# A change to a kernel

A Trainium2 kernel in raw Bass. Each change is traced through the code before it is run; then its result is given, and at the end why.

## The inputs

The reference program's inputs, by name, type and shape:

~~~text
x: float32 [16, 64, 512]
ctx_4096: float32 [16, 64, 512]
L0_attn_Wqkv: float32 [1536, 512]
L0_attn_q_ln_w: float32 [512]
L0_attn_q_ln_b: float32 [512]
L0_attn_k_ln_w: float32 [512]
L0_attn_k_ln_b: float32 [512]
L0_attn_Wout: float32 [512, 512]
L0_xattn_Wq: float32 [4096, 512]
L0_xattn_Wk: float32 [1024, 512]
L0_xattn_Wv: float32 [1024, 512]
L0_xattn_Wd: float32 [512, 4096]
L0_ffn_W_gate: float32 [512, 8]
L0_ffn_b_gate: float32 [8]
L0_ffn_W_e: float32 [8, 512, 512]
L0_ffn_b_e: float32 [8, 512]
~~~

## The kernel

This version passes the check below. Parts that the changes do not touch are left out, as marked.

~~~python
from contextlib import ExitStack
import concourse.bass as bass
from concourse import mybir
F32 = mybir.dt.float32
F32R = mybir.dt.float32r
I32 = mybir.dt.int32
ALU = mybir.AluOpType
ACT = mybir.ActivationFunctionType
AX = mybir.AxisListType
P = 128
B, S, D = 16, 64, 512
TOK = B * S
NT = TOK // P
C = D // P
NH, HD = 32, 16
HPC = P // HD
G, HG, DK = 8, 4, 128
HALF = TOK // 2
TH = NT // 2
E = 8
# ... lines 21 to 27 stand in the diff
    def __init__(self, eng, sem, base):
        self.eng, self.sem, self.base, self.k = eng, sem, base, 0
    def link(self, ins):
        self.k += 1
        ins.then_inc(self.sem, 1)
        self.eng.wait_ge(self.sem, self.base + self.k)
def wait(eng, sem, value):
    if not isinstance(value, int) or value > 0:
        eng.wait_ge(sem, value)
def products(nc, out, lhs, rhs, start=True, stop=True):
    (lh, ll), (rh, rl) = lhs, rhs
    nc.tensor.matmul(out, ll, rh, start=start, stop=False)
    nc.tensor.matmul(out, lh, rl, start=False, stop=False)
    return nc.tensor.matmul(out, lh, rh, start=False, stop=stop)
def rsqrt(nc, chain, var, y, t):
    chain.link(nc.vector.tensor_scalar(var, var, EPS, None, ALU.add))
    chain.link(nc.vector.tensor_scalar(y.bitcast(I32), var.bitcast(I32), -0.5, RSQRT_MAGIC, ALU.mult, ALU.add))
    for _ in range(3):
        chain.link(nc.vector.tensor_tensor(t, y, y, ALU.mult))
        chain.link(nc.vector.scalar_tensor_tensor(t, t, -0.5, var, ALU.mult, ALU.mult))
        chain.link(nc.vector.scalar_tensor_tensor(y, t, 1.5, y, ALU.add, ALU.mult))
def self_attention(nc, top, x_rows, x_cols, w_qkv, w_out, ln_cols, alibi_bias, head_rows):
    with ExitStack() as ctx:
        def sb(name, shape, dt=F32):
            return ctx.enter_context(nc.sbuf_tensor(name, shape, dt))
        def split(name, shape):
            return sb(name + "_hi", shape, F32R), sb(name + "_lo", shape, F32R)
# ... lines 55 to 73 stand in the diff
        lnp = sb("lnp", [P, 4, C])
        st6 = sb("st6", [P, 2, 6])
        mv = sb("mv", [P, 2, 2])
        rstd = sb("rstd", [P, 2])
        tmp2 = sb("tmp2", [P, 2])
        mx = sb("mx", [P, NH])
        den = sb("den", [P, NH])
        def ps(name):
            return ctx.enter_context(nc.psum_tensor(name, [P, D], F32))
# ... lines 83 to 223 stand in the diff
                for c in range(C):
# ... lines 225 to 255 stand in the diff
                act.wait_ge(xt_in, 16 * n + 16)
                wait(act, qkv_done, 3 * n)
                nc.scalar.activation(xt[0][:], xt_raw[:], ACT.Copy).then_inc(xt_hi, 1)
            def affine(n):
                for j, done in ((0, q_affine), (1, k_affine)):
# ... lines 261 to 267 stand in the diff
            def spread_q(n):
                wait(act, scores_done, 4 * n)
                act.wait_ge(q_affine, n + 1)
                for b in range(2):
# ... lines 272 to 349 stand in the diff
                chain.link(last)
                nc.vector.memset(tmp2[:], 0.0)
# ... lines 352 to 357 stand in the diff
                                                   ALU.subtract, ALU.mult)
# ... lines 359 to 378 stand in the diff
                    cols = slice(b * S, (b + 1) * S)
# ... lines 380 to 392 stand in the diff
                    dve.wait_ge(scores_done, 4 * i + c + 1)
                    hs = slice(HPC * c, HPC * (c + 1))
                    nc.vector.scalar_tensor_tensor(probs[:, hs, :], SC[c % 2][:, :].rearrange("p (h k) -> p h k", k=S),
# ... lines 396 to 495 stand in the diff
        def sb(part, shape):
            return ctx.enter_context(nc.sbuf_tensor(name + part, shape, F32))
        self.st6, self.mv = sb("_st6", [P, NT, 6]), sb("_mv", [P, NT, 2])
        self.rstd, self.tmp = sb("_rstd", [P, NT]), sb("_tmp", [P, NT])
        self.step, self.normed, self.turned, self.hi, self.lo = [
            ctx.enter_context(nc.semaphore(name + part)) for part in ("_step", "_normed", "_turned", "_hi", "_lo")]
    def row(self, t):
        return self.x_tok[:, t * D:(t + 1) * D]
    def norm(self, dve):
        nc, chain = self.nc, Chain(dve, self.step, 0)
        for t in range(NT):
            last = nc.vector.bn_stats(self.st6[:, t, :], self.row(t))
        chain.link(last)
        for t in range(NT):
            last = nc.vector.bn_aggr(self.mv[:, t, :], self.st6[:, t, :])
        chain.link(last)
        rsqrt(nc, chain, self.mv[:, :, 1], self.rstd[:], self.tmp[:])
        for t in range(NT):
            nc.vector.tensor_scalar(self.row(t), self.row(t), self.mv[:, t, 0:1], self.rstd[:, t:t + 1],
                                    ALU.subtract, ALU.mult).then_inc(self.normed, 1)
    def turn(self, pe):
        for t in range(NT):
            pe.wait_ge(self.normed, t + 1)
            wait(pe, self.lo, t - len(self.banks) + 1)
            for c in range(C):
                last = self.nc.tensor.transpose(self.banks[t % len(self.banks)][:, c * P:(c + 1) * P],
                                                self.row(t)[:, c * P:(c + 1) * P], self.ident[:])
# ... lines 523 to 525 left out
    def split_hi(self, act):
        for t in range(NT):
            act.wait_ge(self.turned, t + 1)
            self.nc.scalar.activation(self.xt[0][:, :, t * P:(t + 1) * P], self.bank(t), ACT.Copy).then_inc(self.hi, 1)
    def split_lo(self, dve):
        for t in range(NT):
            dve.wait_ge(self.hi, t + 1)
            self.nc.vector.tensor_tensor(self.xt[1][:, :, t * P:(t + 1) * P], self.bank(t),
                                         self.xt[0][:, :, t * P:(t + 1) * P].bitcast(F32),
                                         ALU.subtract).then_inc(self.lo, 1)
def cross_attention(nc, top, xt, ctx_cols, w_q, w_kv, w_d, causal_bias):
    with ExitStack() as ctx:
        def sb(name, shape, dt=F32):
            return ctx.enter_context(nc.sbuf_tensor(name, shape, dt))
        def split(name, shape):
            return sb(name + "_hi", shape, F32R), sb(name + "_lo", shape, F32R)
        def sem(name):
            return ctx.enter_context(nc.semaphore(name))
        x_tok, ident = top["x_tok"], top["ident"]
        raw = sb("c_raw", [P, RING, D])
        ctx_raw = sb("ctx_raw", [P, 2, D])
        ct = split("ct", [P, C, TOK])
        wq = split("wq", [P, HG, C, DK])
        wkv = split("wkv", [P, 2, C, DK])
        wd = split("wd", [P, HG, D])
        q = split("q", [P, 2 * TH, HG, S])
        k = split("k", [P, HALF])
        v = split("v", [P, 2, TH, DK])
        v_cols = sb("v_cols", [P, HALF])
        st = sb("scores_t", [P, TH, HG * S])
        probs = sb("c_probs", [P, TH, 2, 2, S])
        pt = split("c_pt", [P, 2, 2, HG * S])
        ot = split("c_ot", [P, HG, HALF])
        mask = sb("causal", [P, S])
        mx = sb("c_mx", [P, 4 * TH])
        den = sb("c_den", [P, 4 * TH])
        def ps(name):
            return ctx.enter_context(nc.psum_tensor(name, [P, D], F32))
        R = [ps("cR0"), ps("cR1")]
        SC = [ps("cS0"), ps("cS1")]
        T = [ps("cT0"), ps("cT1")]
        O = [ps("cO0"), ps("cO1")]
        nt = NormTurn(nc, ctx, "ln1", top, xt, SC + T)
        raw_in = [sem(f"c_raw_in{i}") for i in range(RING)]
# ... lines 570 to 572 left out
        w_hi, w_lo = sem("c_w_hi"), sem("c_w_lo")
        q_done, k_done, v_done, y_done = sem("q_done"), sem("k_done"), sem("v_done"), sem("c_y_done")
        q_hi, k_hi, v_hi = sem("q_hi"), sem("k_hi"), sem("v_hi")
        q_lo, k_lo, v_lo, y_added = sem("q_lo"), sem("k_lo"), sem("v_lo"), sem("c_y_added")
        vt_out, vt_done = sem("vt_out"), sem("vt_done")
        keyed, st_out = sem("c_keyed"), sem("c_st_out")
        scores_done, masked, row_max = sem("c_scores_done"), sem("c_masked"), sem("c_row_max")
        shifted, exp_done, summed = sem("c_shifted"), sem("c_exp_done"), sem("c_summed")
        inverse, probs_done = sem("c_inverse"), sem("c_probs_done")
        pt_done, pt_hi, pt_lo = sem("c_pt_done"), sem("c_pt_hi"), sem("c_pt_lo")
        pv_done, o_hi, o_lo = sem("c_pv_done"), sem("c_o_hi"), sem("c_o_lo")
        FIRST, PER = HG + 2, 2 * HG + 2
        def unit(g, j):
            return j if g is None else FIRST + PER * g + j
# ... lines 587 to 592 left out
        def _(sp):
            for n in range(2 * C):
                if n >= 2:
                    sp.wait_ge(ct_lo, n - 1)
                sp.dma_start(ctx_raw[:, n % 2, :], ctx_cols[n // 2, n % 2]).then_inc(ctx_in[n % 2], 16)
                if n == 1:
                    sp.dma_start(mask[:], causal_bias).then_inc(mask_in, 16)
                if n < FIRST:
                    if n >= RING:
                        sp.wait_ge(w_lo, n - RING + 1)
                    src = w_q[0, n] if n < HG else w_kv[0, n - HG]
                    sp.dma_start(raw[:, n % RING, :], src).then_inc(raw_in[n % RING], 16)
            def stream(g):
                for j in range(PER):
                    if j >= HG and isinstance(g, int) and g == G - 1:
                        return
                    sp.wait_ge(w_lo, unit(g, j) - RING + 1)
                    src = w_d[g, j] if j < HG else w_q[g + 1, j - HG] if j < 2 * HG else w_kv[g + 1, j - 2 * HG]
                    sp.dma_start(raw[:, slot(j)[0], :], src).then_inc(raw_in[slot(j)[0]], 16)
# ... lines 612 to 616 left out
        def _(pe):
            def project_q(p, g, hf):
                for h in range(HG):
                    pe.wait_ge(w_lo, PER * g + h + 1)
                    if h < 2:
                        if isinstance(p, int) and p == 1:
                            pe.wait_ge((k_lo, v_lo)[h], 1)
                        else:
                            wait(pe, y_added, 4 * p - 5 + h)
# ... lines 626 to 632 left out
            def project_k(p, g, hf):
                pe.wait_ge(w_lo, PER * g + HG + 1)
# ... lines 635 to 653 left out
            def scores(s):
                pe.wait_ge(q_lo, 4 * s + 4)
                pe.wait_ge(k_lo, s + 1)
                for t in range(TH):
                    wait(pe, st_out, 4 * s + t - 1)
                    last = products(nc, SC[t % 2][:, :], [a[:, t * P:(t + 1) * P] for a in k],
                                    [a[:, 2 * t:2 * t + 2, :, :] for a in q])
                    last.then_inc(keyed, 1)
            def turn_scores(s):
                wait(pe, pt_lo, 2 * s)
                for u in range(2):
                    pe.wait_ge(st_out, 4 * s + 2 * u + 2)
                    for t in (2 * u, 2 * u + 1):
                        for r in range(2):
                            col = (t % 2) * 256 + r * 128
                            last = nc.tensor.transpose(T[u][:, col:col + P], st[:, t, r * P:(r + 1) * P], ident[:])
                    last.then_inc(scores_done, 1)
            def turn(s):
                pe.wait_ge(probs_done, s + 1)
                for u in range(2):
                    for t in (2 * u, 2 * u + 1):
                        for r in range(2):
                            col = (t % 2) * 256 + r * 128
                            last = nc.tensor.transpose(T[u][:, col:col + P], probs[:, t, r, :, :], ident[:])
                    last.then_inc(pt_done, 1)
            def weigh(s, u, par):
# ... lines 680 to 682 left out
                for t in range(2):
                    for i, (lv, lp) in enumerate(((1, 0), (0, 1), (0, 0))):
                        for b in range(2):
                            rows = slice(b * S, (b + 1) * S)
# ... lines 687 to 783 left out
            def exps(s):
                act.wait_ge(shifted, s + 1)
                nc.scalar.activation(probs[:], probs[:], ACT.Exp).then_inc(exp_done, 1)
# ... lines 787 to 873 left out
            def invert(s):
                dve.wait_ge(exp_done, s + 1)
                nc.vector.tensor_reduce(den[:], probs[:].rearrange("p t r b k -> p (t r b) k"), AX.X,
                                        ALU.add).then_inc(summed, 1)
                dve.wait_ge(summed, s + 1)
                nc.vector.reciprocal(den[:], den[:]).then_inc(inverse, 1)
            def add_out(s, hf, ts):
                for t in ts:
                    dve.wait_ge(y_done, 4 * s + t + 1)
                    row = nt.row(hf * TH + t)
                    nc.vector.tensor_tensor(row, R[t % 2][:, :], row, ALU.add).then_inc(y_added, 1)
# ... lines 885 to 929 left out
            def softmax(s):
                v2 = probs[:].rearrange("p t r b k -> p (t r b) k")
                pool.wait_ge(row_max, s + 1)
                nc.gpsimd.tensor_tensor(v2, v2, mx[:].unsqueeze(2).broadcast_to([P, 4 * TH, S]),
                                        ALU.subtract).then_inc(shifted, 1)
                pool.wait_ge(inverse, s + 1)
                nc.gpsimd.tensor_tensor(v2, v2, den[:].unsqueeze(2).broadcast_to([P, 4 * TH, S]),
                                        ALU.mult).then_inc(probs_done, 1)
            def step(s, g, hf):
                softmax(s)
                last = isinstance(g, int) and g == G - 1
                if hf == 0:
                    weights_lo(g, range(HG if last else 2 * HG))
                elif not last:
                    weights_lo(g, range(2 * HG, PER))
# ... lines 945 to 958 left out
def experts(nc, top, xt, w_gate, b_gate, w_e, b_e, before, out):
    with ExitStack() as ctx:
        def sb(name, shape, dt=F32):
            return ctx.enter_context(nc.sbuf_tensor(name, shape, dt))
        def split(name, shape):
            return sb(name + "_hi", shape, F32R), sb(name + "_lo", shape, F32R)
        def sem(name):
            return ctx.enter_context(nc.semaphore(name))
        x_tok = top["x_tok"]
        raw = sb("e_raw", [P, 2, C, D])
# ... lines 969 to 987 left out
        def ps(name):
            return ctx.enter_context(nc.psum_tensor(name, [P, D], F32))
        F = [ps(f"eF{i}") for i in range(4)]
        T = [ps("eT0"), ps("eT1")]
# ... lines 992 to 1035 left out
                    last = nc.tensor.transpose(GT[:, t * E:(t + 1) * E], gate[:, t * P:(t + 1) * P], top["ident"][0:E, 0:E])
# ... lines 1037 to 1160 left out
            "ident": ctx.enter_context(nc.sbuf_tensor("ident", [P, P], F32)),
# ... lines 1162 to 1164 left out
        xt = [ctx.enter_context(nc.sbuf_tensor(f"x_cols_{part}", [P, C, TOK], F32R)) for part in ("hi", "lo")]
# ... lines 1166 to 1174 left out
    rows = a(x).reshape(NT, P, D)
# ... lines 1176 to 1209 left out
~~~

## The check

Each version is built for the chip and then run in the instruction-level simulator with its race detector on. The run must end, and the outputs must be finite and agree with the reference within bounds. A version can fail by a data race, a semaphore race, a deadlock, NaN or inf, wrong values, a read of memory that it has not written, or a refusal by the build. The simulator fills memory that was never written with NaN and refuses most reads of bytes that still belong to an earlier tile. The race detector takes semaphore waits and drains, with what follows from them, as order. Queue order serves between TensorE's matmuls and transposes, except in the row-tile case below; on another engine it does not order a compute instruction's write after an earlier compute instruction's read, whatever the distance. It also counts as data races, when nothing orders them, two engines on one PSUM bank and 32-partition quadrant, reads included; two matmuls from different row tiles of one tiling mode into one bank and quadrant; and two Pool instructions in which different Q7 cores both read or both write the same 16 partitions, the cores being counted from each operand's start partition. A wait on an engine's compute instruction covers its earlier compute instructions. Most reads of SBUF or PSUM bytes last written under another tensor's name are refused, padding included.

## Change 1, to the kernel above

~~~diff
--- before.py
+++ after.py
@@ -21,7 +21,6 @@
 CLIP = 8.0
 EPS = 1e-5
 RING = 5
-RING_A = 3
 RSQRT_MAGIC = 1597463007.0
 RSQRT_OPS = 2 + 3 * 3
 class Chain:
@@ -55,19 +54,21 @@
         def sem(name):
             return ctx.enter_context(nc.semaphore(name))
         x_tok, ident = top["x_tok"], top["ident"]
-        raw = sb("a_raw", [P, RING_A, D])
+        raw = sb("a_raw", [P, RING, D])
         wqkv = split("wqkv", [P, 3 * C, D])
         wout = split("wout", [P, C, D])
         xt_raw = sb("xt_raw", [P, C, P])
         xt = split("xt", [P, C, P])
         qk_tok = sb("qk_tok", [P, 2, D])
         qk_col = sb("qk_col", [P, 2, C, P])
+        k_col = sb("k_col", [P, 2, C, P])
         v_tok = sb("v_tok", [P, 2, D])
         qz = split("qz", [P, C, 2, P])
         kblk = split("kblk", [P, C, 2, HPC, S])
-        vblk = split("vblk", [P, 2, C, HPC // 2, P])
+        v_pair = sb("v_pair", [P, NH // 2, 2, 2, 2, HD], F32R)
         probs = sb("probs", [P, NH, S])
         pt = split("pt", [P, 2, HPC // 2, P])
+        att = sb("att", [P, D])
         ot = split("ot", [P, C, P])
         bias = sb("alibi", [P, NH, S])
         heads = sb("heads", [P, HPC])
@@ -83,141 +84,135 @@
         R = [ps("aR0"), ps("aR1")]
         SC = [ps("aS0"), ps("aS1")]
         T = [ps("aT0"), ps("aT1")]
-        O = ps("aO")
-        Y = ps("aY")
-        raw_in = [sem(f"raw_in{i}") for i in range(RING_A)]
+        O, Y = ps("aO"), ps("aY")
+        OY = [O, Y]
+        raw_in = [sem(f"raw_in{i}") for i in range(RING)]
         w_hi = sem("w_hi")
-        w_lo = sem("w_lo")
-        x_in = sem("x_in")
-        par_in = sem("par_in")
-        xt_in = sem("xt_in")
-        xt_hi = sem("xt_hi")
-        xt_lo = sem("xt_lo")
-        zeroed = sem("zeroed")
-        ident_z = sem("ident_z")
-        ident_in = sem("ident_in")
+        w_lo = [sem("w_lo_dve"), sem("w_lo_pool")]
+        x_in, par_in = sem("x_in"), sem("par_in")
+        xt_in, xt_hi, xt_lo = sem("xt_in"), sem("xt_hi"), sem("xt_lo")
+        zeroed, ident_z, ident_in = sem("zeroed"), sem("ident_z"), sem("ident_in")
         qkv_done = sem("qkv_done")
         clipped = sem("clipped")
         v_swapped = sem("v_swapped")
         qk_normed = sem("qk_normed")
         qkt_done = sem("qkt_done")
-        q_affine = sem("q_affine")
-        k_affine = sem("k_affine")
-        qz_hi = sem("qz_hi")
-        qz_lo = sem("qz_lo")
-        k_split = sem("k_split")
-        kblk_hi = sem("kblk_hi")
-        kblk_lo = sem("kblk_lo")
-        vblk_hi = sem("vblk_hi")
-        vblk_lo = sem("vblk_lo")
+        q_affine, k_affine = sem("q_affine"), sem("k_affine")
+        qz_hi, qz_lo = sem("qz_hi"), sem("qz_lo")
+        k_hi, k_split = sem("a_k_hi"), sem("k_split")
+        kblk_hi, kblk_lo = sem("kblk_hi"), sem("kblk_lo")
+        v_hi, v_lo = sem("a_v_hi"), sem("a_v_lo")
         scores_done = sem("scores_done")
         masked = sem("masked")
         row_max = sem("row_max")
         shifted = sem("shifted")
         exp_done = sem("exp_done")
-        inverse = sem("inverse")
-        probs_done = sem("probs_done")
+        summed, inverse = sem("summed"), sem("inverse")
         pt_done = sem("pt_done")
-        pt_hi = sem("pt_hi")
-        pt_lo = sem("pt_lo")
+        pt_hi, pt_lo = sem("pt_hi"), sem("pt_lo")
         pv_done = sem("pv_done")
-        ot_hi = sem("ot_hi")
-        ot_lo = sem("ot_lo")
-        y_done = sem("y_done")
-        y_added = sem("y_added")
+        att_out = sem("att_out")
+        att_scaled, att_done = sem("att_scaled"), sem("att_done")
+        ot_hi, ot_lo = sem("ot_hi"), sem("ot_lo")
+        y_done, y_added = sem("y_done"), sem("y_added")
         step_n = sem("a_step_n")
-        step_i = sem("a_step_i")
-        def vblk_diag(a, b, h):
-            flat = a[h * S:(h + 1) * S, b, :, :, :].rearrange("p c j (g d) -> p c (j g) d", d=HD)
-            return flat[:, :, h:h + 31:HPC + 2, :]
         def v_heads(b, h):
-            return v_tok[h * S:(h + 1) * S, int(h != b), :].rearrange("p (c j g d) -> p c j g d", c=C, g=2, d=HD)[:, :, :, h, :]
+            return v_tok[h * S:(h + 1) * S, int(h != b), :].rearrange("p (r g d) -> p r g d", g=2, d=HD)[:, :, h, :]
+        def v_place(part, b, h):
+            return v_pair[h * S:(h + 1) * S, :, part, b, h, :]
         block = ctx.enter_context(nc.Block())
         NU = 3 * C + C
+        def weight(n):
+            return (wqkv, n) if n < 3 * C else (wout, n - 3 * C)
         @block.sync
         def _(sp):
             sp.dma_start(xt_raw[:], x_cols[0]).then_inc(xt_in, 16)
             for n in range(NU):
-                if n >= RING_A:
-                    sp.wait_ge(w_lo, n - RING_A + 1)
+                if n >= RING:
+                    sp.wait_ge(w_lo[(n - RING) % 2], (n - RING) // 2 + 1)
                 src = w_qkv[n] if n < 3 * C else w_out[n - 3 * C]
-                sp.dma_start(raw[:, n % RING_A, :], src).then_inc(raw_in[n % RING_A], 16)
-                if n == 4:
+                sp.dma_start(raw[:, n % RING, :], src).then_inc(raw_in[n % RING], 16)
+                if n == RING - 1:
                     sp.dma_start(lnp[:], ln_cols).then_inc(par_in, 16)
                     sp.dma_start(heads[:], head_rows).then_inc(par_in, 16)
                     sp.dma_start(bias[:], alibi_bias).then_inc(par_in, 16)
             sp.dma_start(x_tok[:].rearrange("p (t d) -> p t d", t=NT), x_rows).then_inc(x_in, 16)
             def swap_v(n):
                 sp.wait_ge(clipped, 3 * n + 3)
-                wait(sp, vblk_lo, n)
                 for h in range(2):
                     sp.dma_start(v_tok[h * S:(h + 1) * S, 1, :],
                                  v_tok[(1 - h) * S:(2 - h) * S, 0, :]).then_inc(v_swapped, 16)
-            swap_v(0)
-            with sp.Fori(1, NT) as n:
+            def load_x(n):
                 sp.wait_ge(xt_hi, n)
                 sp.wait_ge(xt_lo, n)
                 sp.dma_start(xt_raw[:], x_cols[n]).then_inc(xt_in, 16)
-                swap_v(n)
+            load_x(1)
+            swap_v(0)
+            with sp.Fori(2, NT) as n:
+                load_x(n)
+                swap_v(n - 1)
+            swap_v(NT - 1)
         @block.tensor
         def _(pe):
-            def qkv(n):
+            def project(n, js):
                 pe.wait_ge(xt_hi, n + 1)
                 pe.wait_ge(xt_lo, n + 1)
-                for j in range(3):
+                for j in js:
                     wait(pe, clipped, 3 * n + max(j - 1, 0))
                     if isinstance(n, int):
-                        pe.wait_ge(w_hi, C * (j + 1))
-                        pe.wait_ge(w_lo, C * (j + 1))
+                        for m in range(2):
+                            pe.wait_ge(w_lo[m], C * (j + 1) // 2)
                     for c in range(C):
                         last = products(nc, R[j % 2][:, :], [a[:, c, :] for a in xt],
                                         [a[:, C * j + c, :] for a in wqkv], start=(c == 0), stop=(c == C - 1))
                     last.then_inc(qkv_done, 1)
             def turn_qk(n):
                 pe.wait_ge(qk_normed, n + 1)
-                wait(pe, pt_lo, 4 * n - 4)
                 for j in range(2):
+                    wait(pe, (pt_lo, ot_lo)[j], (4 * (n - 1), n - 1)[j])
                     for c in range(C):
-                        last = nc.tensor.transpose(T[j][:, c * P:(c + 1) * P],
+                        last = nc.tensor.transpose(T[1 - j][:, c * P:(c + 1) * P],
                                                    qk_tok[:, j, c * P:(c + 1) * P], ident[:])
                     last.then_inc(qkt_done, 1)
             def scores(i):
                 pe.wait_ge(qz_hi, i + 1)
                 pe.wait_ge(qz_lo, i + 1)
                 pe.wait_ge(kblk_hi, i + 1)
-                pe.wait_ge(kblk_lo, i + 1)
                 for c in range(C):
+                    pe.wait_ge(kblk_lo, 4 * i + c + 1)
                     wait(pe, masked, 4 * i + max(c - 1, 0))
                     for b in range(2):
                         last = products(nc, SC[c % 2][:, :], [a[:, c, b, :] for a in qz],
                                         [a[:, c, b, :, :] for a in kblk], start=(b == 0), stop=(b == 1))
                     last.then_inc(scores_done, 1)
-            def values(i, n):
+            def values(i, more):
                 def turn(c):
-                    pe.wait_ge(probs_done, 2 * i + c // 2 + 1)
+                    pe.wait_ge(exp_done, 2 * i + c // 2 + 1)
                     if c < 2:
-                        if n is not None:
-                            pe.wait_ge((q_affine, k_affine)[c], n + 1)
+                        wait(pe, (pt_lo, ot_lo)[c], (4 * i, i)[c])
+                        if more:
+                            pe.wait_ge((q_affine, k_affine)[c], i + 2)
                     else:
                         pe.wait_ge(pt_lo, 4 * i + c - 1)
                     for j in range(HPC // 2):
                         h = HPC * c + 2 * j
-                        last = nc.tensor.transpose(T[c % 2][:, j * P:(j + 1) * P], probs[:, h:h + 2, :],
+                        last = nc.tensor.transpose(T[1 - c % 2][:, j * P:(j + 1) * P], probs[:, h:h + 2, :],
                                                    ident[:])
                     last.then_inc(pt_done, 1)
                 def weigh(c):
                     pe.wait_ge(pt_hi, 4 * i + c + 1)
                     pe.wait_ge(pt_lo, 4 * i + c + 1)
                     if c == 0:
-                        pe.wait_ge(vblk_hi, i + 1)
-                        pe.wait_ge(vblk_lo, i + 1)
-                        wait(pe, ot_lo, i)
-                    for b in range(2):
-                        for j in range(HPC // 2):
-                            last = products(nc, O[:, c * P + b * S:c * P + (b + 1) * S],
-                                            [a[:, b, c, j, :] for a in vblk],
-                                            [a[:, c % 2, j, b * S:(b + 1) * S] for a in pt],
-                                            start=(j == 0), stop=(j == HPC // 2 - 1))
+                        pe.wait_ge(v_hi, i + 1)
+                        pe.wait_ge(v_lo, 2 * i + 2)
+                    if c == 1:
+                        wait(pe, y_added, i)
+                    wait(pe, att_out, 4 * i + c - 1)
+                    for j in range(HPC // 2):
+                        cols = OY[c % 2][:, j * P:(j + 1) * P]
+                        v = v_pair[:, HPC // 2 * c + j, :, :, :, :]
+                        nc.tensor.matmul(cols, pt[1][:, c % 2, j, :], v, start=True, stop=False)
+                        last = nc.tensor.matmul(cols, pt[0][:, c % 2, j, :], v, start=False, stop=True)
                     last.then_inc(pv_done, 1)
                 turn(0)
                 turn(1)
@@ -225,31 +220,46 @@
                     weigh(c)
                     if c + 2 < C:
                         turn(c + 2)
-            def project(i):
+            def turn_att(i):
+                pe.wait_ge(att_scaled, i + 1)
+                pe.wait_ge(pt_lo, 4 * i + 4)
+                for c in range(C):
+                    last = nc.tensor.transpose(T[0][:, c * P:(c + 1) * P], att[:, c * P:(c + 1) * P], ident[:])
+                last.then_inc(att_done, 1)
+            def project_out(i):
                 pe.wait_ge(ot_hi, i + 1)
                 pe.wait_ge(ot_lo, i + 1)
-                wait(pe, y_added, i)
+                pe.wait_ge(att_out, 4 * i + 4)
                 for c in range(C):
                     last = products(nc, Y[:, :], [a[:, c, :] for a in ot], [a[:, c, :] for a in wout],
                                     start=(c == 0), stop=(c == C - 1))
                 last.then_inc(y_done, 1)
+            def step(i, before=True, one=True, two=True):
+                scores(i)
+                if before:
+                    turn_att(i - 1)
+                if one:
+                    turn_qk(i + 1)
+                if two:
+                    project(i + 2, (0, 1))
+                if before:
+                    project_out(i - 1)
+                values(i, one)
+                if two:
+                    project(i + 2, (2,))
             pe.wait_ge(ident_in, 1)
-            qkv(0)
+            project(0, range(3))
             turn_qk(0)
-            pe.wait_ge(w_hi, NU)
-            pe.wait_ge(w_lo, NU)
-            def tile(i):
-                scores(i)
-                qkv(i + 1)
-                turn_qk(i + 1)
-                values(i, i + 1)
-                project(i)
-            tile(0)
-            with pe.Fori(1, NT - 1) as i:
-                tile(i)
-            scores(NT - 1)
-            values(NT - 1, None)
-            project(NT - 1)
+            project(1, range(3))
+            for m in range(2):
+                pe.wait_ge(w_lo[m], NU // 2)
+            step(0, before=False)
+            with pe.Fori(1, NT - 2) as i:
+                step(i)
+            step(NT - 2, two=False)
+            step(NT - 1, one=False, two=False)
+            turn_att(NT - 1)
+            project_out(NT - 1)
         @block.scalar
         def _(act):
             def split_x(n):
@@ -261,7 +271,7 @@
                     act.wait_ge(qkt_done, 2 * n + j + 1)
                     wait(act, (qz_lo, k_split)[j], n)
                     for c in range(C):
-                        last = nc.scalar.activation(qk_col[:, j, c, :], T[j][:, c * P:(c + 1) * P],
+                        last = nc.scalar.activation(qk_col[:, j, c, :], T[1 - j][:, c * P:(c + 1) * P],
                                                     ACT.Identity, bias=lnp[:, 2 * j + 1, c:c + 1],
                                                     scale=lnp[:, 2 * j, c:c + 1])
                     last.then_inc(done, 1)
@@ -272,78 +282,85 @@
                     last = nc.scalar.activation(qz[0][:, :, b, b * S:(b + 1) * S],
                                                 qk_col[:, 0, :, b * S:(b + 1) * S], ACT.Copy)
                 last.then_inc(qz_hi, 1)
-            def spread_k(n):
-                act.wait_ge(k_split, n + 1)
-                wait(act, scores_done, 4 * n)
-                for h in range(HPC):
-                    last = nc.scalar.activation(kblk[1][:, :, :, h, :],
-                                                qk_tok[:, 1, :].rearrange("p (c b t) -> p c b t", c=C, b=2),
+            def spread_k(n, hs):
+                if 0 in hs:
+                    act.wait_ge(k_hi, n + 1)
+                    wait(act, scores_done, 4 * n)
+                for h in hs:
+                    last = nc.scalar.activation(kblk[0][:, :, :, h, :],
+                                                k_col[:, 0, :, :].rearrange("p c (b t) -> p c b t", b=2),
                                                 ACT.Copy, scale=heads[:, h:h + 1])
-                last.then_inc(kblk_lo, 1)
+                if HPC - 1 in hs:
+                    last.then_inc(kblk_hi, 1)
             def spread_v(n):
-                act.wait_ge(clipped, 3 * n + 3)
                 act.wait_ge(v_swapped, 32 * n + 32)
                 wait(act, pv_done, 4 * n)
                 for b in range(2):
                     for h in range(2):
-                        rows = slice(h * S, (h + 1) * S)
-                        dst = vblk_diag(vblk[0], b, h)
-                        last = nc.scalar.activation(dst, v_heads(b, h), ACT.Copy)
-                last.then_inc(vblk_hi, 1)
+                        last = nc.scalar.activation(v_place(0, b, h), v_heads(b, h), ACT.Copy)
+                last.then_inc(v_hi, 1)
             def exps(i):
                 for f in range(2):
                     act.wait_ge(shifted, 2 * i + f + 1)
                     v = probs[:, f * NH // 2:(f + 1) * NH // 2, :]
                     nc.scalar.activation(v, v, ACT.Exp).then_inc(exp_done, 1)
-            def probs_hi(i):
+            def probs_hi(i, c):
+                act.wait_ge(pt_done, 4 * i + c + 1)
+                wait(act, pv_done, 4 * i + max(c - 1, 0))
+                nc.scalar.activation(pt[0][:, c % 2, :, :], T[1 - c % 2][:, :], ACT.Copy).then_inc(pt_hi, 1)
+            def att_hi(i):
+                act.wait_ge(att_done, i + 1)
+                wait(act, y_done, i)
+                nc.scalar.activation(ot[0][:], T[0][:, :], ACT.Copy).then_inc(ot_hi, 1)
+            def step(i, before=True, one=True, two=True):
+                if two:
+                    split_x(i + 2)
+                if before:
+                    att_hi(i - 1)
+                exps(i)
+                if one:
+                    affine(i + 1)
+                    spread_q(i + 1)
+                    spread_k(i + 1, range(4))
                 for c in range(C):
-                    act.wait_ge(pt_done, 4 * i + c + 1)
-                    wait(act, pv_done, 4 * i + max(c - 1, 0))
-                    nc.scalar.activation(pt[0][:, c % 2, :, :], T[c % 2][:, :], ACT.Copy).then_inc(pt_hi, 1)
-                act.wait_ge(pv_done, 4 * i + 4)
-                wait(act, y_done, i)
-                nc.scalar.activation(ot[0][:], O[:, :], ACT.Copy).then_inc(ot_hi, 1)
+                    probs_hi(i, c)
+                    if one:
+                        spread_k(i + 1, [4 + c])
+                if one:
+                    spread_v(i + 1)
             split_x(0)
             for n in range(NU):
-                act.wait_ge(raw_in[n % RING_A], 16 * (n // RING_A) + 16)
-                dst = wqkv[0][:, n, :] if n < 3 * C else wout[0][:, n - 3 * C, :]
-                nc.scalar.activation(dst, raw[:, n % RING_A, :], ACT.Copy).then_inc(w_hi, 1)
+                act.wait_ge(raw_in[n % RING], 16 * (n // RING) + 16)
+                w, at = weight(n)
+                nc.scalar.activation(w[0][:, at, :], raw[:, n % RING, :], ACT.Copy).then_inc(w_hi, 1)
             act.wait_ge(par_in, 48)
-            act.wait_ge(zeroed, 4)
+            act.wait_ge(zeroed, 3)
+            split_x(1)
             affine(0)
             spread_q(0)
-            spread_k(0)
+            spread_k(0, range(HPC))
             spread_v(0)
-            def tile(i):
-                split_x(i + 1)
-                exps(i)
-                affine(i + 1)
-                spread_q(i + 1)
-                probs_hi(i)
-                spread_k(i + 1)
-                spread_v(i + 1)
-            tile(0)
-            with act.Fori(1, NT - 1) as i:
-                tile(i)
-            exps(NT - 1)
-            probs_hi(NT - 1)
+            step(0, before=False)
+            with act.Fori(1, NT - 2) as i:
+                step(i)
+            step(NT - 2, two=False)
+            step(NT - 1, one=False, two=False)
+            att_hi(NT - 1)
         @block.vector
         def _(dve):
-            def split_x(n):
-                dve.wait_ge(xt_hi, n + 1)
-                nc.vector.tensor_tensor(xt[1][:], xt_raw[:], xt[0][:].bitcast(F32), ALU.subtract).then_inc(xt_lo, 1)
+            STEPS_N = 2 + RSQRT_OPS
             def clip(n, item, dst):
                 dve.wait_ge(qkv_done, 3 * n + item + 1)
                 nc.vector.tensor_scalar(dst, R[item % 2][:, :], CLIP, -CLIP, ALU.min, ALU.max).then_inc(clipped, 1)
-            def clip_qk(n):
+            def clip_v(n):
+                wait(dve, v_hi, n)
+                wait(dve, v_lo, 2 * n)
+                clip(n, 2, v_tok[:, 0, :])
+            def stats(n):
                 wait(dve, qkt_done, 2 * n)
-                wait(dve, kblk_lo, n)
                 for j in range(2):
                     clip(n, j, qk_tok[:, j, :])
-            def clip_v(n):
-                wait(dve, vblk_hi, n)
-                clip(n, 2, v_tok[:, 0, :])
-            def norm_qk(n, chain):
+                chain = Chain(dve, step_n, STEPS_N * n)
                 dve.wait_ge(clipped, 3 * n + 2)
                 for j in range(2):
                     last = nc.vector.bn_stats(st6[:, j, :], qk_tok[:, j, :])
@@ -352,6 +369,8 @@
                 for j in range(2):
                     last = nc.vector.bn_aggr(mv[:, j, :], st6[:, j, :])
                 chain.link(last)
+                return chain
+            def norm(n, chain):
                 rsqrt(nc, chain, mv[:, :, 1], rstd[:], tmp2[:])
                 for j in range(2):
                     last = nc.vector.tensor_scalar(qk_tok[:, j, :], qk_tok[:, j, :], mv[:, j, 0:1], rstd[:, j:j + 1],
@@ -359,20 +378,13 @@
                 last.then_inc(qk_normed, 1)
             def split_k(n):
                 dve.wait_ge(k_affine, n + 1)
-                hi, lo = [qk_tok[:, j, :] for j in range(2)]
-                col = qk_col[:, 1, :, :].rearrange("p c t -> p (c t)")
-                nc.vector.tensor_copy(hi.bitcast(F32R), col).then_inc(step_n, 1)
-                dve.wait_ge(step_n, STEPS_N * n + STEPS_N)
-                nc.vector.tensor_tensor(lo.bitcast(F32R), col, hi, ALU.subtract).then_inc(k_split, 1)
-            def spread_k(n, hs):
-                if 0 in hs:
-                    wait(dve, scores_done, 4 * n)
-                for h in hs:
-                    last = nc.vector.tensor_scalar(kblk[0][:, :, :, h, :],
-                                                   qk_tok[:, 0, :].rearrange("p (c b t) -> p c b t", c=C, b=2),
-                                                   heads[:, h:h + 1], None, ALU.mult)
-                if HPC - 1 in hs:
-                    last.then_inc(kblk_hi, 1)
+                wait(dve, kblk_hi, n)
+                wait(dve, kblk_lo, 4 * n)
+                col = qk_col[:, 1, :, :]
+                nc.vector.tensor_copy(k_col[:, 0, :, :].bitcast(F32R), col).then_inc(k_hi, 1)
+                dve.wait_ge(k_hi, n + 1)
+                nc.vector.tensor_tensor(k_col[:, 1, :, :].bitcast(F32R), col, k_col[:, 0, :, :],
+                                        ALU.subtract).then_inc(k_split, 1)
             def spread_q(n):
                 dve.wait_ge(qz_hi, n + 1)
                 for b in range(2):
@@ -380,13 +392,8 @@
                     last = nc.vector.tensor_tensor(qz[1][:, :, b, cols], qk_col[:, 0, :, cols],
                                                    qz[0][:, :, b, cols].bitcast(F32), ALU.subtract)
                 last.then_inc(qz_lo, 1)
-            def spread_v(n):
-                dve.wait_ge(vblk_hi, n + 1)
-                for b in range(2):
-                    for h in range(2):
-                        last = nc.vector.tensor_tensor(vblk_diag(vblk[1], b, h), v_heads(b, h),
-                                                       vblk_diag(vblk[0], b, h).bitcast(F32), ALU.subtract)
-                last.then_inc(vblk_lo, 1)
+            def half(f):
+                return slice(f * NH // 2, (f + 1) * NH // 2)
             def mask(i):
                 wait(dve, pt_done, 4 * i)
                 for c in range(C):
@@ -396,100 +403,149 @@
                                                    HD ** -0.5, bias[:, hs, :], ALU.mult, ALU.add).then_inc(masked, 1)
                     if c % 2 == 1:
                         f = c // 2
-                        hf = slice(f * NH // 2, (f + 1) * NH // 2)
                         dve.wait_ge(masked, 4 * i + c + 1)
-                        nc.vector.tensor_reduce(mx[:, hf], probs[:, hf, :], AX.X, ALU.max).then_inc(row_max, 1)
-            def invert(i, chain):
+                        nc.vector.tensor_reduce(mx[:, half(f)], probs[:, half(f), :], AX.X, ALU.max).then_inc(row_max, 1)
+            def invert(i):
+                wait(dve, att_scaled, i)
                 for f in range(2):
-                    hf = slice(f * NH // 2, (f + 1) * NH // 2)
                     dve.wait_ge(exp_done, 2 * i + f + 1)
-                    chain.link(nc.vector.tensor_reduce(den[:, hf], probs[:, hf, :], AX.X, ALU.add))
-                    nc.vector.reciprocal(den[:, hf], den[:, hf]).then_inc(inverse, 1)
-            def probs_lo(i, cs):
-                for c in cs:
-                    dve.wait_ge(pt_hi, 4 * i + c + 1)
-                    nc.vector.tensor_tensor(pt[1][:, c % 2, :, :].rearrange("p j t -> p (j t)"), T[c % 2][:, :],
-                                            pt[0][:, c % 2, :, :].rearrange("p j t -> p (j t)").bitcast(F32),
-                                            ALU.subtract).then_inc(pt_lo, 1)
-            def finish(i):
+                    nc.vector.tensor_reduce(den[:, half(f)], probs[:, half(f), :], AX.X, ALU.add).then_inc(summed, 1)
+                dve.wait_ge(summed, 2 * i + 2)
+                nc.vector.reciprocal(den[:], den[:]).then_inc(inverse, 1)
+            def probs_lo(i, c):
+                dve.wait_ge(pt_hi, 4 * i + c + 1)
+                nc.vector.tensor_tensor(pt[1][:, c % 2, :, :].rearrange("p j t -> p (j t)"), T[1 - c % 2][:, :],
+                                        pt[0][:, c % 2, :, :].rearrange("p j t -> p (j t)").bitcast(F32),
+                                        ALU.subtract).then_inc(pt_lo, 1)
+            def gather(i, c):
+                dve.wait_ge(pv_done, 4 * i + c + 1)
+                if c == 0:
+                    wait(dve, att_done, i)
+                for b in range(2):
+                    rows = slice(b * S, (b + 1) * S)
+                    parts = OY[c % 2][rows, :].rearrange("p (j x b gd) -> p j b gd x", x=2, b=2, gd=2 * HD)[:, :, b, :, :]
+                    last = nc.vector.tensor_reduce(att[rows, c * P:(c + 1) * P].rearrange("p (j gd) -> p j gd", gd=2 * HD),
+                                                   parts, AX.X, ALU.add)
+                last.then_inc(att_out, 1)
+            def att_lo(i):
                 dve.wait_ge(ot_hi, i + 1)
-                nc.vector.tensor_tensor(ot[1][:].rearrange("p c t -> p (c t)"), O[:, :],
+                nc.vector.tensor_tensor(ot[1][:].rearrange("p c t -> p (c t)"), T[0][:, :],
                                         ot[0][:].rearrange("p c t -> p (c t)").bitcast(F32),
                                         ALU.subtract).then_inc(ot_lo, 1)
+            def add_out(i):
                 dve.wait_ge(y_done, i + 1)
                 rows = x_tok[:, bass.ds(i * D, D)]
                 nc.vector.tensor_tensor(rows, Y[:, :], rows, ALU.add).then_inc(y_added, 1)
-            STEPS_N = 2 + RSQRT_OPS + 1
-            def chain_n(n):
-                return Chain(dve, step_n, STEPS_N * n)
-            split_x(0)
-            for n in range(NU):
+            def step(i, before=True, one=True, two=True):
+                mask(i)
+                if before:
+                    att_lo(i - 1)
+                if one:
+                    split_k(i + 1)
+                    spread_q(i + 1)
+                invert(i)
+                if two:
+                    chain = stats(i + 2)
+                if before:
+                    add_out(i - 1)
+                probs_lo(i, 0)
+                probs_lo(i, 1)
+                gather(i, 0)
+                probs_lo(i, 2)
+                gather(i, 1)
+                probs_lo(i, 3)
+                gather(i, 2)
+                gather(i, 3)
+                if two:
+                    norm(i + 2, chain)
+                    clip_v(i + 2)
+            for n in range(0, NU, 2):
                 dve.wait_ge(w_hi, n + 1)
-                w, k = (wqkv, n) if n < 3 * C else (wout, n - 3 * C)
-                nc.vector.tensor_tensor(w[1][:, k, :], raw[:, n % RING_A, :], w[0][:, k, :].bitcast(F32),
-                                        ALU.subtract).then_inc(w_lo, 1)
-            clip_qk(0)
+                w, at = weight(n)
+                nc.vector.tensor_tensor(w[1][:, at, :], raw[:, n % RING, :], w[0][:, at, :].bitcast(F32),
+                                        ALU.subtract).then_inc(w_lo[0], 1)
+            norm(0, stats(0))
             clip_v(0)
-            norm_qk(0, chain_n(0))
+            dve.wait_ge(zeroed, 3)
+            split_k(0)
+            spread_q(0)
+            norm(1, stats(1))
+            clip_v(1)
             dve.wait_ge(par_in, 48)
-            split_k(0)
-            dve.wait_ge(k_split, 1)
-            dve.wait_ge(zeroed, 4)
-            spread_k(0, range(HPC))
-            spread_q(0)
-            spread_v(0)
             dve.wait_ge(x_in, 16)
-            def tile(i):
-                n = i + 1
-                split_x(n)
-                mask(i)
-                clip_qk(n)
-                invert(i, Chain(dve, step_i, 2 * i))
-                clip_v(n)
-                norm_qk(n, chain_n(n))
-                probs_lo(i, [0, 1])
-                split_k(n)
-                dve.wait_ge(k_split, n + 1)
-                spread_k(n, range(4))
-                probs_lo(i, [2])
-                spread_k(n, range(4, 6))
-                probs_lo(i, [3])
-                spread_k(n, range(6, 8))
-                spread_q(n)
-                finish(i)
-                spread_v(n)
-            tile(0)
-            with dve.Fori(1, NT - 1) as i:
-                tile(i)
-            i = NT - 1
-            mask(i)
-            invert(i, Chain(dve, step_i, 2 * i))
-            probs_lo(i, range(4))
-            finish(i)
+            step(0, before=False)
+            with dve.Fori(1, NT - 2) as i:
+                step(i)
+            step(NT - 2, two=False)
+            step(NT - 1, one=False, two=False)
+            att_lo(NT - 1)
+            add_out(NT - 1)
         @block.gpsimd
         def _(pool):
-            nc.gpsimd.memset(ident[:], 0.0).then_inc(ident_z, 1)
-            pool.wait_ge(ident_z, 1)
-            nc.gpsimd.affine_select(out=ident[:], in_=ident[:], compare_op=ALU.not_equal, fill=1.0, base=0,
-                                    pattern=[[-1, P]], channel_multiplier=1).then_inc(ident_in, 1)
-            for a in (qz[0], qz[1], vblk[0], vblk[1]):
-                nc.gpsimd.memset(a[:].bitcast(F32), 0.0).then_inc(zeroed, 1)
-            def softmax(i):
+            def split_x(n):
+                pool.wait_ge(xt_hi, n + 1)
+                nc.gpsimd.tensor_tensor(xt[1][:], xt_raw[:], xt[0][:].bitcast(F32), ALU.subtract).then_inc(xt_lo, 1)
+            def spread_k(n):
+                pool.wait_ge(k_split, n + 1)
+                wait(pool, scores_done, 4 * n)
+                for c in range(C):
+                    k = k_col[:, 1, c, :].rearrange("p (b t) -> p b t", b=2).unsqueeze(2)
+                    nc.gpsimd.tensor_tensor(kblk[1][:, c, :, :, :], k.broadcast_to([P, 2, HPC, S]),
+                                            heads[:].unsqueeze(1).unsqueeze(3).broadcast_to([P, 2, HPC, S]),
+                                            ALU.mult).then_inc(kblk_lo, 1)
+            def spread_v(n):
+                pool.wait_ge(v_hi, n + 1)
+                pool.wait_ge(kblk_lo, 4 * n + 4)
+                for h in range(2):
+                    for b in range(2):
+                        last = nc.gpsimd.tensor_tensor(v_place(1, b, h), v_heads(b, h),
+                                                       v_place(0, b, h).bitcast(F32), ALU.subtract)
+                    last.then_inc(v_lo, 1)
+                    pool.wait_ge(v_lo, 2 * n + h + 1)
+            def shift(i):
                 for f in range(2):
                     hf = slice(f * NH // 2, (f + 1) * NH // 2)
                     v = probs[:, hf, :]
                     pool.wait_ge(row_max, 2 * i + f + 1)
                     nc.gpsimd.tensor_tensor(v, v, mx[:, hf].unsqueeze(2).broadcast_to([P, NH // 2, S]),
                                             ALU.subtract).then_inc(shifted, 1)
-                for f in range(2):
-                    hf = slice(f * NH // 2, (f + 1) * NH // 2)
-                    v = probs[:, hf, :]
-                    pool.wait_ge(inverse, 2 * i + f + 1)
-                    nc.gpsimd.tensor_tensor(v, v, den[:, hf].unsqueeze(2).broadcast_to([P, NH // 2, S]),
-                                            ALU.mult).then_inc(probs_done, 1)
-            softmax(0)
-            with pool.Fori(1, NT) as i:
-                softmax(i)
+            def scale(i):
+                pool.wait_ge(inverse, i + 1)
+                pool.wait_ge(att_out, 4 * i + 4)
+                v = att[:].rearrange("p (h d) -> p h d", d=HD)
+                nc.gpsimd.tensor_tensor(v, v, den[:].unsqueeze(2).broadcast_to([P, NH, HD]),
+                                        ALU.mult).then_inc(att_scaled, 1)
+            def step(i, one=True, two=True):
+                if two:
+                    split_x(i + 2)
+                shift(i)
+                if one:
+                    spread_k(i + 1)
+                    spread_v(i + 1)
+                scale(i)
+            nc.gpsimd.memset(ident[:], 0.0).then_inc(ident_z, 1)
+            pool.wait_ge(ident_z, 1)
+            nc.gpsimd.affine_select(out=ident[:], in_=ident[:], compare_op=ALU.not_equal, fill=1.0, base=0,
+                                    pattern=[[-1, P]], channel_multiplier=1).then_inc(ident_in, 1)
+            split_x(0)
+            for n in range(1, NU, 2):
+                pool.wait_ge(w_hi, n + 1)
+                w, at = weight(n)
+                nc.gpsimd.tensor_tensor(w[1][:, at, :], raw[:, n % RING, :], w[0][:, at, :].bitcast(F32),
+                                        ALU.subtract).then_inc(w_lo[1], 1)
+                if n < 7:
+                    a = (qz[0], qz[1], v_pair)[n // 2]
+                    nc.gpsimd.memset(a[:].bitcast(F32), 0.0).then_inc(zeroed, 1)
+            split_x(1)
+            pool.wait_ge(zeroed, 3)
+            pool.wait_ge(par_in, 48)
+            spread_k(0)
+            spread_v(0)
+            step(0)
+            with pool.Fori(1, NT - 2) as i:
+                step(i)
+            step(NT - 2, two=False)
+            step(NT - 1, one=False, two=False)
 class NormTurn:
     def __init__(self, nc, ctx, name, top, xt, banks):
         self.nc, self.x_tok, self.ident, self.xt, self.banks = nc, top["x_tok"], top["ident"], xt, banks
~~~

### Trace

1. The hunks in order.
- `RING_A` goes; `a_raw` takes `RING` = 5 slots.
- New buffers `k_col`, `v_pair`, `att`; the `vblk` pair goes.
- `O`, `Y` are also `OY`. `w_lo` becomes two semaphores; `k_hi`, `v_hi`, `v_lo`, `summed`, `att_out`, `att_scaled`, `att_done` are new.
- Sync: ring waits, `load_x`, `swap_v` without its `vblk_lo` wait.
- PE: `project` runs two tiles ahead, T banks swap to `T[1 - j]`, `values` weighs unnormalised probabilities, `turn_att` and `project_out` lag one tile.
- ACT: `spread_k` makes `kblk[0]`, `spread_v` writes `v_pair`, `att_hi` is new.
- DVE: `stats`/`norm` are split, plus `split_k` through `k_col`, `gather`, `att_lo`, `add_out`.
- Pool: `split_x`, odd weights, `spread_k`, `spread_v`, `shift`, `scale`.

2. Space. `vblk` gave up 2 x 16 KiB per partition. Added are 4 (raw), 4 (`k_col`), 8 (`v_pair`) and 2 (`att`) KiB. The net is 14 KiB less.

3. Weight ring. Sync at n=5 waits `w_lo[0] >= 1` (weight 0, DVE); n=6 waits `w_lo[1] >= 1` (weight 1, Pool); n=15 waits `w_lo[0] >= 6` (weight 10). Each matches slot n % 5. The low part waited `w_hi >= n+1`, so the ACT read is covered. PE in `project(0)` waits 2, 4, 6 on both semaphores, which are weights 0-3, 0-7, 0-11. The missing `w_hi` wait follows from `w_lo`. Pool memsets at n=1,3,5 give `zeroed` = 3; ACT, DVE and Pool wait for 3 before filling those buffers.

4. R banks. `project(n)` j=0 waits `clipped >= 3n` (tile n-1 item 2, bank R0); j=2 waits 3n+1 (item 0, R0). j=1 uses R1, freed at 3n-1. DVE order is items 0, 1 in `stats(n)` and item 2 in `clip_v(n)`, so the counts hold although `norm` sits between.

5. Chain counts. `stats` links 2, `rsqrt` 11; `STEPS_N = 2 + RSQRT_OPS` = 13, since the old extra step for the k copy now uses `k_hi`. Can `bn_aggr` for tile n overwrite `mv` while the last `tensor_scalar` of n-1 reads it? `stats` waits `qkt_done >= 2n`, and PE had waited `qk_normed >= n`; closed. The same wait frees `qk_tok`. The `tmp2` memset follows linked reads.

6. xt. `split_x(n)` on ACT waits `qkv_done >= 3n`; Pool's waits `xt_hi`. `load_x(n)` waits both splits of n-1 before overwriting `xt_raw`. At n=2: `xt_in` 48, `qkv_done` 6, `xt_hi` and `xt_lo` 2. All are consistent.

7. V path. Does removing `wait(sp, vblk_lo, n)` expose `v_tok[:,1]`? `swap_v(n)` waits `clipped >= 3n+3`, whose `clip_v(n)` waited `v_hi >= n` and `v_lo >= 2n`, thus both readers of n-1; closed. `v_hi >= n` in turn waited `v_swapped >= 32n`, so the DMA's read of `v_tok[:,0]` ended too. `v_pair` is rewritten after `pv_done >= 4n`.

8. Pool cores. `spread_v` at h=1 starts at partition 64, so cores 0-3 take partitions that cores 4-7 own in full-width instructions. The Trainium skill's GPSIMD page warns that consecutive Pool instructions are no barrier between cores. Before the first small instruction stands `pool.wait_ge(kblk_lo, 4 * n + 4)`, covering `split_x`, `shift` and `spread_k`; after each h stands `pool.wait_ge(v_lo, 2 * n + h + 1)`. The two b instructions of one h share a start. Closed on both sides. No Pool operand is in PSUM.

9. K path. `split_k(n)` waits `k_affine`, `kblk_hi >= n`, `kblk_lo >= 4n`, freeing `k_col`. ACT reads part 0 after `k_hi`, Pool part 1 after `k_split`. Both `kblk` writers wait `scores_done >= 4n`. Pool shapes: k `[P,2,1,64]` and heads `[P,1,8,1]` broadcast to `[P,2,8,64]`, four blocks, matching `scores`' wait `4i+c+1`. ACT's single-head pieces 4 to 7 follow the waits made at head 0; `kblk_hi` rises at head 7.

10. T banks. T1 takes turns 0 and 2 and q; T0 takes turns 1 and 3, k and att. `turn_att(i-1)` waits `pt_lo >= 4i`, so turn 3's readers are done. `turn_qk(i+1)` waits `pt_lo >= 4i` for T1 and `ot_lo >= i` for T0. `turn(0)` and `turn(1)` wait `q_affine`, `k_affine` at i+2. In the last step, without those, `ot_lo >= 7` still guards T0. `turn_qk(1)` has no positive waits, but `scores(0)` waited `qz_hi >= 1`, an ACT increment issued after both affine reads of tile 0. ACT and DVE reads of one T bank are separated by `pt_hi` or `ot_hi`.

11. O and Y. weigh c waits `att_out >= 4i+c-1`. At i=1: c=0 needs 3 (`gather(0,2)`, bank O), c=1 needs 4 (`gather(0,3)`, Y) and `y_added >= 1`, c=2 needs 5, c=3 needs 6. `project_out(i)` waits `att_out >= 4i+4`. No reader shares a bank with a PE write. In each 128-column group, the low matmul starts and the high one ends before the next j starts, so clearing the bank's bits, as the PSUM page describes, loses no open sum.

12. Values. `v_place` puts head 2r+h on row half h, columns (part, b, h, d); other columns are zero from the memset. `pt` rows are (head of pair, key), columns (b, token). The matmul yields token rows by (x, b, g, d), 128 wide. `gather` takes b equal to the row half and sums x, stored at head*16+d. Every PSUM column read was written. Scaling by `1/den` after the sum is equal, since `den` is per token and head. The transpose restores feature rows for `ot`. The moving operand is one contiguous 128-element run with four free dims, both operands F32R.

13. `att`, `den`, `probs`. `gather(i,0)` waits `att_done >= i`; `invert` waits `att_scaled >= i` before `den` is rewritten and waits `summed`, which also ends the reads of `probs` before the next `mask`. `mask` waits `pt_done >= 4i` for PE's reads. `scale` waits `inverse` and `att_out >= 4i+4`.

14. Progress, step i. DVE: mask, `att_lo(i-1)` (needs `turn_att(i-1)`, after `scores(i)`), `split_k(i+1)` (needs `affine(i+1)`, whose k bank needs that `ot_lo`, already issued), invert, stats, `add_out(i-1)`, then probs and gathers. Is there a cycle between Pool and DVE? `spread_v(i+1)` waits `v_hi`, after `pv_done >= 4i+4`, which needs gathers 0 and 1, not `scale(i)`. `scale(i)` follows; `clip_v(i+2)` waits `v_lo`, not `scale`. In `weigh(3)` the `att_out >= 4i+2` needs `gather(i,1)`, after `probs_lo(i,2)`; no cycle. Preamble: `clip_v(1)` needs `spread_v(0)`, which needs `swap_v(0)` and `split_k(0)`, both issued without it.

15. Ends. Loops run i=1..5, with 0, 6, 7 outside; `project` reaches 7, `swap_v(7)` waits 24 = 3*8, `turn_att(7)` waits `att_scaled >= 8` from Pool's last step, and `add_out(7)` waits `y_done >= 8`. Every counter matches.

16. Forecast. No fault was found. The riskiest new access is the half-partition Pool write in `spread_v`, closed by the `kblk_lo` and `v_lo` waits; next is weigh into Y, closed by `y_added` and `att_out`. What remains is the builder's view of the five-dimensional moving operand. A pass is expected.

Verdict before the run: it passes the check (chance of passing: 87 in 100).

### Result

The version passed the check.

## Why change 1 passed

A near version failed with a data race:

~~~text
RaceCondition: Serialization hazard (Pool instruction with Q7 core 4 reading SBUF partitions 64-79 then Pool instruction with Q7 core 0 reading SBUF partitions 64-79): the earlier instruction is Pool instruction #24 and engine Pool is only synchronized with Pool instructions through #17 when the current instruction issues; two Q7 cores both reading, or both writing, the same 16 SBUF partitions at the same time can corrupt data and hang the Pool engine (seen on trn2 hardware). Make the Pool engine wait for the earlier instruction's completion before it issues the current one.
Earlier instruction:
[cut]
~~~

From that version to this one:

~~~diff
--- before.py
+++ after.py
@@ -140,5 +140,4 @@
             def swap_v(n):
                 sp.wait_ge(clipped, 3 * n + 3)
-                wait(sp, v_lo, n)
                 for h in range(2):
                     sp.dma_start(v_tok[h * S:(h + 1) * S, 1, :],
@@ -206,5 +205,5 @@
                     if c == 0:
                         pe.wait_ge(v_hi, i + 1)
-                        pe.wait_ge(v_lo, i + 1)
+                        pe.wait_ge(v_lo, 2 * i + 2)
                     if c == 1:
                         wait(pe, y_added, i)
@@ -356,5 +355,5 @@
             def clip_v(n):
                 wait(dve, v_hi, n)
-                wait(dve, v_lo, n)
+                wait(dve, v_lo, 2 * n)
                 clip(n, 2, v_tok[:, 0, :])
             def stats(n):
@@ -497,9 +496,11 @@
             def spread_v(n):
                 pool.wait_ge(v_hi, n + 1)
-                for b in range(2):
-                    for h in range(2):
+                pool.wait_ge(kblk_lo, 4 * n + 4)
+                for h in range(2):
+                    for b in range(2):
                         last = nc.gpsimd.tensor_tensor(v_place(1, b, h), v_heads(b, h),
                                                        v_place(0, b, h).bitcast(F32), ALU.subtract)
-                last.then_inc(v_lo, 1)
+                    last.then_inc(v_lo, 1)
+                    pool.wait_ge(v_lo, 2 * n + h + 1)
             def shift(i):
                 for f in range(2):
~~~

The easiest place to break was Pool's half-partition work in `spread_v`. At `h=1` its operands start at partition 64, so core 0 handles partitions 64-79. In a full-width instruction core 4 handles them.

The rule comes from the check and the message: two Pool instructions in which different Q7 cores both read, or both write, the same 16 partitions need a wait or an explicit drain between them. The GPSIMD page of the Trainium skill adds that consecutive Pool instructions are no barrier between cores.

The near version went from `spread_k` into `spread_v` with only the `v_hi` wait and no wait on the `kblk_lo` increments. Its message reports core 4, then core 0, reading 64-79, with Pool synchronised only through #17 when the earlier instruction is #24. An `h=0` instruction uses only partitions 0-63, so the earlier one is full-width, likely one of `spread_k`'s multiplies. The message does not name it.

Here `pool.wait_ge(kblk_lo, 4 * n + 4)` ends `spread_k` first. Grouping by `h`, with `pool.wait_ge(v_lo, 2 * n + h + 1)`, ends the start-64 pair before the next full-width instruction, `split_x(2)` after the preamble and `scale(i)` in a step. The near version lacked that exit wait too, but its message reports the entry side, so no printed run tests the exit wait by itself. The readers of `v_lo` count two per tile: `2 * i + 2` and `2 * n`.

The trace in hindsight. Step 8 decided it: it found the core shift at start 64 and closed both entry and exit with the printed waits. Step 10 has one false statement: "`turn_qk(1)` has no positive waits". It waits `qk_normed >= 2`; only its two bank waits are zero, and `qz_hi >= 1` does cover those banks. The other counts hold on recounting: 14 KiB net less, 13 chain steps, `w_lo` 1, 1 and 6, `att_out` 3 to 6 at i=1, and `v_swapped` and `clipped` per tile. The result settles step 16's doubt about the builder and the moving operand with four free dimensions: the build accepted it. It settles nothing about a chip.

To carry over. When a change gives Pool instructions operands starting at partition 64 beside full-width ones, check for a wait on completion or an explicit drain both before the first and after the last of them, reads as well as writes, and recount every reader of a semaphore whose increments per tile change.
